# A change to a kernel

A Trainium2 kernel in raw Bass. Each change is traced through the code before it is run; then its result is given, and at the end why.

## The inputs

From the reference program:

~~~python
kernel_name = 'mk_early_fusion_d2_tok_img768_r4_1d703c'
~~~

The reference program's inputs, by name, type and shape:

~~~text
x: float32 [32, 3, 128, 128]
txt: float32 [32, 32, 192]
L0_tok_weight: float32 [192, 3, 16, 16]
L0_tok_move_bias: float32 [3]
L0_attn_Wq: float32 [192, 192]
L0_attn_bq: float32 [192]
L0_attn_Wk: float32 [192, 192]
L0_attn_bk: float32 [192]
L0_attn_Wv: float32 [192, 192]
L0_attn_bv: float32 [192]
L0_attn_Wo: float32 [192, 192]
L0_attn_bo: float32 [192]
L0_ffn_slots: float32 [64, 192]
L0_ffn_scale: float32 [64]
L0_ffn_fc1_weight: float32 [64, 192, 768]
L0_ffn_fc1_bias: float32 [64, 768]
L0_ffn_fc2_weight: float32 [64, 768, 192]
L0_ffn_fc2_bias: float32 [64, 192]
L0_ffn_norm_weight: float32 [192]
L1_attn_Wq: float32 [192, 192]
L1_attn_Wk: float32 [192, 192]
L1_attn_Wv: float32 [192, 192]
L1_ffn_Wr: float32 [192, 8]
L1_ffn_W1: float32 [8, 192, 768]
L1_ffn_b1: float32 [8, 768]
L1_ffn_W2: float32 [8, 768, 192]
L1_ffn_b2: float32 [8, 192]
~~~

## The kernel

This version passes the check below. Parts that the changes do not touch are left out, as marked.

~~~python
from contextlib import ExitStack
import itertools
import numpy as np
import concourse.bass as bass
from concourse import mybir
F32 = mybir.dt.float32
BF16 = mybir.dt.bfloat16
F32R = mybir.dt.float32r
ALU = mybir.AluOpType
ACT = mybir.ActivationFunctionType
AX = mybir.AxisListType
B = 32
T_IMG, T_TXT = 64, 32
T = T_IMG + T_TXT
D = 192
HALF = D // 2
PATCH, CIN = 16, 3
KP = CIN * PATCH * PATCH
KC = KP // 128
NH, DH = 12, 16
HH = NH // 2
HPAD = 32
HG = 128 // HPAD
NG = NH // HG
TB = T // HPAD
def head_at(r, s):
    return HH * (s // 2) + 2 * r + s % 2
NS = 64
F = 768
FC = F // 128
GS = 8
NGR = NS // GS
SC = 4
# ... lines 34 to 40 stand in the diff
NW2 = FC * NW2K
NW = 2 * NW1 + NW2
PIECE = F
DX = 4 * 64
NTILES = 55
NTOK = B * T
NX = 4
NPAIR = 2 * B
assert NTILES >= (2 * NTOK + NE * 127) // 128 and UNIT == SC * FC * D
EPS = 1e-5
UNROLL = 4
N_CLOCK = 384
def item(eng, sem, b, per=1):
    eng.wait_ge(sem, b * per + per)
def reused(eng, sem, b, depth, per=1):
    if not isinstance(b, int) or b >= depth:
        eng.wait_ge(sem, b * per - (depth - 1) * per)
def steps(eng, n, stages, unroll=UNROLL, depth=UNROLL):
    last = max(lag for _, lag in stages)
    first = -(-(last + depth) // unroll) * unroll
    for t in range(first):
        for stage, lag in stages:
            if t >= lag:
                stage(t - lag, (t - lag) % unroll)
    end = n // unroll
    with eng.Fori(first // unroll, end) as j:
        for u in range(unroll):
            for stage, lag in stages:
                stage(j * unroll + (u - lag), (u - lag) % unroll)
    for t in range(end * unroll, n + last):
        for stage, lag in stages:
            if t - lag < n:
                stage(t - lag, (t - lag) % unroll)
def few_steps(n, stages, unroll=2):
    for t in range(n + max(lag for _, lag in stages)):
        for stage, lag in stages:
            if 0 <= t - lag < n:
                stage(t - lag, (t - lag) % unroll)
class Prog:
    def __init__(self, nc):
        self.nc = nc
        self.live = []
    def phase_sem(self, name):
        s = self.nc.alloc_semaphore(name)
        self.live.append(s)
        return s
    def clear_sems(self):
        self.nc.clear_and_free_semaphores(self.live)
        self.nc.all_engine_barrier()
        self.live = []
def build(nc, A):
    with ExitStack() as ctx:
        g = Prog(nc)
        def sem(name):
            return ctx.enter_context(nc.semaphore(name))
        def sb(name, shape, dt=F32):
            return ctx.enter_context(nc.sbuf_tensor(name, shape, dt))
        g.ident = sb("ident", [128, 128])
        g.idx = sb("idx", [128, NTILES], mybir.dt.uint32)
        g.cw = sb("cw", [128, NTILES])
        g.te = sb("te", [128, NTILES], mybir.dt.int32)
        g.s_const = sem("s_const")
        g.stats = sb("stats", [T, B, 6])
# ... lines 104 to 110 stand in the diff
        g.ring = [g.flat[:, u * UNIT:(u + 1) * UNIT] for u in range(NF)]
        g.raw = g.flat[:, (NF - 2) * UNIT:NF * UNIT]
        g.h = g.flat[0:T, NF * UNIT:].rearrange("p (b d) -> p b d", d=D)
        g.s_e, g.s_hi, g.s_lo, g.s_top, g.s_b1r = (sem(n) for n in ("s_e", "s_hi", "s_lo", "s_top", "s_b1r"))
        g.s_x = [sem(f"s_x{i}") for i in range(NX)]
        g.s_add = sem("s_add")
        g.s_ring = [sem(f"s_ring{i}") for i in range(NU)]
        psum = ctx.enter_context(nc.psum_tensor("psum", [128, 8, 512], F32))
        g.ps = psum
        with ExitStack() as lists:
            def small(name, shape):
                return lists.enter_context(nc.sbuf_tensor(name, shape, F32))
            with ExitStack() as layer0:
                def small0(name, shape):
                    return layer0.enter_context(nc.sbuf_tensor(name, shape, F32))
                g.ring.append(small0("ring_last", [128, UNIT])[:, :])
                g.nw = small0("nw", [T, D])
                g.slT = small0("slT", [HALF, 2, NS])
                with ExitStack() as weights:
                    def weight(name, shape):
                        return weights.enter_context(nc.sbuf_tensor("a_" + name, shape, F32))
                    g.a0 = dict(wqk=weight("wqk", [HALF + 1, 2, 2 * D]), wv=weight("wv", [HALF + 1, 2, D]),
                                wo=weight("wo", [128, 2, D]), bo=weight("bo", [T, D]), hmask=weight("hmask", [HALF, 2]),
                                sl=weight("sl", [NS, D]), sl_scale=weight("sl_scale", [NS, 1]))
                    g.s_w0, g.s_slw = g.phase_sem("a_w"), g.phase_sem("a_slw")
                    embed(nc, A, g)
                    attention0(nc, A, g)
                soft_moe(nc, A, g)
            g.clear_sems()
            held.close()
            expert_weights(nc, g, held)
            g.lg = small("t_lg", [T, B, NE])
            g.colsum = small("t_colsum", [T, NE])
            g.iota, g.padrow = small("iota", [128, 128]), small("padrow", [128, 2])
            g.before, g.tokid = small("before", [T, T]), small("tokid", [T, B])
            g.s_rw = g.phase_sem("s_rw")
            attention1(nc, A, g)
            route(nc, A, g)
        expert_tiles(nc, A, g)
        held.close()
def layernorm_scale(eng_v, eng_s, g, s):
    st = g.stats
    mean, half_diff, var, sq = (g.lnt[:, i, :] for i in range(4))
    if eng_v is not None:
        v = eng_v
        v.tensor_tensor(mean, st[:, :, 1], st[:, :, 4], ALU.add).then_inc(s, 1)
        v.tensor_tensor(half_diff, st[:, :, 1], st[:, :, 4], ALU.subtract).then_inc(s, 1)
        v.tensor_tensor(var, st[:, :, 2], st[:, :, 5], ALU.add).then_inc(s, 1)
        v.wait_ge(s, 3)
        v.tensor_tensor(half_diff, half_diff, half_diff, ALU.mult).then_inc(s, 1)
        v.tensor_scalar(var, var, 1.0 / D, EPS, ALU.mult, ALU.add).then_inc(s, 1)
        v.wait_ge(s, 5)
        v.scalar_tensor_tensor(var, half_diff, 0.25, var, ALU.mult, ALU.add).then_inc(s, 1)
        v.wait_ge(s, 7)
        v.reciprocal(g.rstd[:, :], sq).then_inc(s, 1)
        v.wait_ge(s, 8)
        v.scalar_tensor_tensor(g.nmr[:, :], mean, -0.5, g.rstd[:, :], ALU.mult, ALU.mult).then_inc(s, 1)
        v.wait_ge(s, 9)
    if eng_s is not None:
        eng_s.wait_ge(s, 6)
        eng_s.activation(sq, var, ACT.Sqrt).then_inc(s, 1)
def expert_weights(nc, g, held):
    def halves(name, shape):
        return held.enter_context(nc.sbuf_tensor("w_" + name, shape, F32R))
    names = ("a", "b", *range(FC))
    size = {n: NW1 if n in ("a", "b") else NW2K for n in names}
    full = {n: g.flat[:, at:at + size[n]] for n, at in zip(names, itertools.accumulate(size.values(), initial=0))}
    lo = {n: halves(f"lo_{n}", [128, size[n]])[:, :] for n in ("a", "b")}
    pairs = halves("pairs", [128, 2, FC, NW2K])
    hi = {n: halves(f"hi_{n}", [128, size[n]])[:, :] for n in ("a", "b")}
    for k in range(FC):
        lo[k], hi[k] = pairs[:, 0, k, :], pairs[:, 1, k, :]
    g.w_lo = {n: lo[n].rearrange("p (e f) -> p e f", e=NE) for n in ("a", "b")}
# ... lines 184 to 190 left out
def use_order():
    pairs = [(0, 0)]
    for gr in range(NGR):
        if gr + 1 < NGR:
            pairs.append((gr + 1, 0))
        pairs.append((gr, 2))
    return [(gr, part + i) for gr, part in pairs for i in range(2)]
ORDER = use_order()
TURN = {unit: u for u, unit in enumerate(ORDER)}
def load_unit(sp, A, g, u):
    gr, part = ORDER[u]
    src = A["slot_w1"][2 * gr + part] if part < 2 else A["slot_w2"][2 * gr + part - 2]
    sp.dma_start(g.ring[u % NU], src).then_inc(g.s_ring[u % NU], 16)
def load_attention0(sp, A, g):
    w = g.a0
    sp.dma_start(w["sl"][:, :], A["slots"]).then_inc(g.s_slw, 16)
    sp.dma_start(w["sl_scale"][:, :], A["slot_scale"].unsqueeze(1)).then_inc(g.s_slw, 16)
    sp.dma_start(g.nw[:, :], A["norm_w"].unsqueeze(0).broadcast_to([T, D])).then_inc(g.s_slw, 16)
# ... lines 209 to 283 left out
            for k in range(KC):
                mm = pe.matmul(g.ps[:, 7, 0:D], ones[:, :], w_raw[:, k, :], start=(k == 0), stop=(k == KC - 1))
            mm.then_inc(s_sfps, 1)
            pe.wait_ge(s_wsign, 1)
            with pe.Fori(0, NCH) as c:
                item(pe, s_edge, c)
                for u in range(TPC):
                    pe.wait_ge(s_out, c * (2 * TPC) + 2 * (u + 1))
                    for k in range(KC):
                        mm = pe.matmul(g.ps[:, u, 0:D], x_sign[:, k, bass.ds(c * CH + u * 128, 128)],
                                       w_sign[:, k, :], start=(k == 0), stop=(k == KC - 1))
                    mm.then_inc(s_tile, 1)
        @block.vector
        def _(v):
            v.sem_inc(s_out, 2 * TPC)
            v.wait_ge(s_sfps, 1)
            v.tensor_copy(sf[:, :], g.ps[:, 7, 0:D]).then_inc(s_sf, 1)
            v.wait_ge(s_sf, 1)
            def scale_tiles(c):
                for u in range(TPC):
                    v.wait_ge(s_tile, c * TPC + u + 1)
                    for i in range(2):
                        b = c * (2 * TPC) + 2 * u + i
                        v.tensor_tensor(g.h[0:T_IMG, bass.ds(b, 1), :],
                                        g.ps[64 * i:64 * i + 64, u, 0:D].unsqueeze(1),
                                        sf[64 * i:64 * i + 64, :].unsqueeze(1), ALU.mult).then_inc(s_out, 1)
            v.wait_ge(s_txt, 16)
            with v.Fori(0, NCH) as c:
                scale_tiles(c)
                v.wait_ge(s_out, c * SPC + (SPC + 2 * TPC))
                for i in range(SPC):
                    v.bn_stats(g.stats[:, bass.ds(c * SPC + i, 1), :].rearrange("p a s -> p (a s)"),
                               g.h[:, bass.ds(c * SPC + i, 1), :].rearrange("p a d -> p (a d)")).then_inc(s_stats, 1)
            v.wait_ge(s_stats, B)
            layernorm_scale(v, None, g, s_ln)
def attention0(nc, A, g):
    with ExitStack() as ctx:
        def sem(name):
            return g.phase_sem("a_" + name)
        def sb(name, shape, dt=F32):
            return ctx.enter_context(nc.sbuf_tensor("a_" + name, shape, dt))
        wqk, wv, wo, bo, hmask, sl, sl_scale = (
            g.a0[n] for n in ("wqk", "wv", "wo", "bo", "hmask", "sl", "sl_scale"))
        xn = sb("xn", [T, 2, D])
        xT = sb("xT", [HALF + 1, 2, 2, T])
        qT = sb("qT", [HALF, 2, 2, T])
        kT = sb("kT", [HALF, 2, 2, 2, T])
        vv = sb("vv", [T, 4, NH, HPAD])
        p = sb("p", [T, 2, NH, T])
        pT = sb("pT", [T, NG, HG, T])
        oT = sb("oT", [128, 2, T])
        turned = sb("turned", [128, NG, TB, HPAD])
        recip = sb("recip", [128, NG, TB])
        packed = sb("packed", [128, TB, HG, DH])
        sl_junk = sb("sl_junk", [NS, D])
        sl_n = sb("sl_n", [NS, 4])
        mx = sb("mx", [T, 2, NH])
        s_w, s_slw = g.s_w0, g.s_slw
        s_set, s_vset = sem("set"), sem("vset")
        s_xn, s_bo, s_xTp, s_xTs, s_qp, s_kp, s_vp, s_qs, s_ks, s_vs = (
            sem(n) for n in ("xn", "bo", "xTp", "xTs", "qp", "kp", "vp", "qs", "ks", "vs"))
        s_sc, s_mx, s_sub, s_exp, s_sum = (sem(n) for n in ("sc", "mx", "sub", "exp", "sum"))
        s_pTp, s_pTs, s_oTp, s_oTs, s_op, s_res, s_st, s_ln = (
            sem(n) for n in ("pTp", "pTs", "oTp", "oTs", "op", "res", "st", "ln"))
        s_sl, s_slroot, s_slT = (sem(n) for n in ("sl", "slroot", "slT"))
        slT_ps = g.ps[0:HALF, 7, 0:2 * NS].rearrange("p (k s) -> p k s", k=2)
        bank_x = g.ps[:, 0, :]
        bank_q = g.ps[0:HALF, 1, 0:2 * T].rearrange("p (m t) -> p m t", t=T)
        bank_k = g.ps[0:HALF, 1, 2 * T:4 * T].rearrange("p (m t) -> p m t", t=T)
        bank_oT = g.ps[:, 2, 0:NG * T].rearrange("p (r t) -> p r t", t=T)
        bank_out = g.ps[0:T, 2, NG * T:NG * T + D]
        scores = g.ps[0:T, 3:6, 0:HG * T].rearrange("p r (h t) -> p r h t", t=T)
        bank_pT = [g.ps[0:T, 6 + r % 2, 0:HG * T] for r in range(NG)]
# ... lines 357 to 363 stand in the diff
            pool.memset(vv[:, :, :, :], 1.0).then_inc(s_vset, 1)
            pool.wait_ge(s_vset, 1)
            pool.memset(xT[HALF:HALF + 1, :, 1, :], 1.0).then_inc(s_set, 1)
            pool.wait_ge(s_w, 7 * 16)
            def norm_input(b, i):
                reused(pool, s_xTp, b, 2)
                pool.tensor_scalar(xn[:, i % 2, :].unsqueeze(1), g.h[:, bass.ds(b, 1), :], g.rstd[:, bass.ds(b, 1)],
                                   g.nmr[:, bass.ds(b, 1)], ALU.mult, ALU.add).then_inc(s_xn, 1)
            def add_bias(b, i):
                item(pool, s_xn, b)
                hb = g.h[:, bass.ds(b, 1), :]
                pool.tensor_tensor(hb, hb, bo[:, :].unsqueeze(1), ALU.add).then_inc(s_bo, 1)
            few_steps(B, [(norm_input, 0), (add_bias, 0)], UNROLL)
        @block.scalar
        def _(act):
            act.wait_ge(s_slw, 48)
            act.activation(sl_junk[:, :], sl[:, :], ACT.Square, accum_out=sl_n[:, 0:1]).then_inc(s_sl, 1)
            act.wait_ge(s_sl, 1)
            act.activation(sl_n[:, 1:2], sl_n[:, 0:1], ACT.Sqrt).then_inc(s_slroot, 1)
            act.wait_ge(s_vset, 1)
            act.wait_ge(s_w, 7 * 16)
            def x_copy(b, i):
                item(act, s_xTp, b)
                reused(act, s_vp, b, 2)
                act.activation(xT[0:HALF, i % 2, :, :],
                               bank_x[0:HALF, 0:2 * T].rearrange("p (k t) -> p k t", k=2), ACT.Copy).then_inc(s_xTs, 1)
            def q_copy(b, i):
                item(act, s_qp, b)
                reused(act, s_sc, b, 2)
                act.activation(qT[:, i % 2, :, :], bank_q[:, :, :], ACT.Copy).then_inc(s_qs, 1)
            def k_copy(b, i):
                item(act, s_kp, b)
                reused(act, s_sc, b, 2)
                for par in range(2):
                    ins = act.activation(kT[:, i % 2, :, par, :], bank_k[:, :, :], ACT.Copy, scale=hmask[:, par:par + 1])
                ins.then_inc(s_ks, 1)
            def v_copy(b, i):
                item(act, s_vp, b)
                reused(act, s_oTp, b, 4)
                act.activation(vv[:, i, :, 0:DH],
                               bank_x[0:T, 2 * T:2 * T + D].rearrange("p (h d) -> p h d", d=DH), ACT.Copy).then_inc(s_vs, 1)
            def exponent(b, i):
                item(act, s_sub, b)
                act.activation(p[:, i % 2, :, :], p[:, i % 2, :, :], ACT.Exp, scale=DH ** -0.5).then_inc(s_exp, 1)
            def p_copy(b, r):
                act.wait_ge(s_pTp, b * NG + r + 1)
                reused(act, s_oTp, b, 1)
                act.activation(pT[:, r, :, :], bank_pT[r].rearrange("p (h t) -> p h t", t=T), ACT.Copy).then_inc(s_pTs, 1)
            def p_copy_first(b, i):
                p_copy(b, 0)
                p_copy(b, 1)
            def p_copy_last(b, i):
                p_copy(b, 2)
            steps(act, B, [(x_copy, 0), (p_copy_first, 3), (q_copy, 1), (p_copy_last, 3), (k_copy, 1), (v_copy, 1),
                           (exponent, 2)])
            layernorm_scale(None, act, g, s_ln)
        @block.vector
        def _(v):
            def residual(b, i):
                item(v, s_op, b)
                item(v, s_bo, b)
                hb = g.h[:, bass.ds(b, 1), :]
                v.tensor_tensor(hb, bank_out.unsqueeze(1), hb, ALU.add).then_inc(s_res, 1)
                v.wait_ge(s_res, b + 1)
                v.bn_stats(g.stats[:, bass.ds(b, 1), :].rearrange("p a s -> p (a s)"),
                           hb.rearrange("p a d -> p (a d)")).then_inc(s_st, 1)
            def maximum(b, i):
                item(v, s_sc, b)
                v.tensor_reduce(mx[:, i % 2, :].rearrange("p (r h) -> p r h", r=NG), scores, AX.X, ALU.max).then_inc(s_mx, 1)
            def subtract(b, i):
                item(v, s_mx, b)
                reused(v, s_pTp, b, 2, NG)
                v.tensor_tensor(p[:, i % 2, :, :].rearrange("p (r h) t -> p r h t", r=NG), scores,
# ... lines 437 to 465 left out
        def _(pe):
            pe.wait_ge(g.s_const, 16)
            pe.wait_ge(s_sl, 4)
            for k in range(2):
                mm = pe.transpose(slT_ps[:, k, :], sl[:, k * HALF:(k + 1) * HALF], g.ident[0:NS, 0:NS])
# ... lines 471 to 502 left out
            def score(b, i):
                item(pe, s_ks, b)
                reused(pe, s_sub, b, 1)
                for hf in range(2):
                    for r in range(NG):
                        rows = slice(HPAD * r, HPAD * r + HPAD)
                        mm = pe.matmul(g.ps[0:T, 3 + r, 2 * hf * T:2 * (hf + 1) * T], qT[rows, i % 2, hf, :],
                                       kT[rows, i % 2, hf, :, :].rearrange("p a t -> p (a t)"), start=True, stop=True,
# ... lines 511 to 544 left out
def soft_moe(nc, A, g):
    with ExitStack() as ctx:
        def sb(name, shape, dt=F32):
            return ctx.enter_context(nc.sbuf_tensor("m_" + name, shape, dt))
        g.yT = sb("yT", [128, KQ, SH, B])
        g.combT = sb("combT", [128, B, T])
        dispatch(nc, A, g)
        g.y2 = sb("y2", [128, B, D])
        slot_ffn(nc, A, g)
        combine(nc, A, g)
def keep_clock(pe, g, n):
    pe.wait_ge(g.s_ring[0], 16)
    for _ in range(n):
        pe.matmul(g.ps[:, 3, 0:N_CLOCK], g.ident[:, :], g.ring[0][:, 0:N_CLOCK], start=True, stop=True)
def dispatch(nc, A, g):
# ... lines 560 to 562 left out
    with ExitStack() as ctx:
# ... lines 564 to 570 left out
        lg = sb("lg", [T, B, NS])
        dm = sb("dm", [NS, 2, CH, T])
        dT = sb("dT", [T, 2, CH, NS])
        cs = sb("cs", [T, 2, 3, CH])
        dsm = sb("dsm", [NS, 2, 3, CH])
# ... lines 576 to 588 left out
        raw = g.ps[0:T, 4:8, :].rearrange("p n (b s) -> p (n b) s", s=NS)
        b_lgT = g.ps[0:NS, 0, 0:CH * T].rearrange("p (b t) -> p b t", b=CH)
        b_dT = g.ps[0:T, 1, 0:CH * NS].rearrange("p (b s) -> p b s", b=CH)
        b_cT = g.ps[:, 2, 0:CH * T].rearrange("p (b t) -> p b t", b=CH)
        b_y = g.ps[:, 3, 0:CH * KQ * SH].rearrange("p (b k s) -> p b k s", b=CH, k=KQ)
# ... lines 594 to 596 left out
        def chunk(q):
            return slice(q * CH, (q + 1) * CH)
        @block.vector
        def _(v):
# ... lines 601 to 639 left out
            def logits(q, i):
                v.tensor_tensor(lg[:, chunk(q), :], raw[:, chunk(q), :], wide(lg_scale[:, chunk(q)], NS),
# ... lines 642 to 663 left out
            def scale_turned(q, i):
                item(v, s_dTp, q)
                reused(v, s_yp, q, 2)
                v.tensor_tensor(dT[:, i, :, :], b_dT, wide(in_scale[:, chunk(q)], NS), ALU.mult).then_inc(s_dTs, 1)
            few_steps(NQ, [(dispatch_max, 1), (logits, 0), (scale_turned, 2), (dispatch_sum, 1), (combine_sum, 1)])
        @block.gpsimd
        def _(pool):
            def combine_sub(q, i):
                item(pool, s_cmx, q)
                item(pool, s_lgT, q)
                pool.tensor_tensor(lg[:, chunk(q), :], lg[:, chunk(q), :], wide(cs[:, i, 0, :], NS),
                                   ALU.subtract).then_inc(s_csub, 1)
            def scale_c(q, i):
                item(pool, s_crs, q)
                pool.tensor_tensor(lg[:, chunk(q), :], lg[:, chunk(q), :], wide(cs[:, i, 2, :], NS),
# ... lines 679 to 684 left out
        def _(act):
# ... lines 686 to 705 left out
            def turned_copy(q, i):
                item(act, s_cTp, q)
                act.activation(g.combT[:, chunk(q), :], b_cT, ACT.Copy).then_inc(s_cTs, 1)
            def y_copy(q, i):
                item(act, s_yp, q)
                act.activation(g.yT[:, :, :, chunk(q)].rearrange("p k s b -> p b k s"), b_y,
                               ACT.Copy).then_inc(s_ys, 1)
            few_steps(NQ, [(dispatch_exp, 1), (combine_exp, 1), (turned_copy, 2), (y_copy, 3)])
        @block.tensor
        def _(pe):
            def transpose_x(q, i):
                item(pe, s_u, q, 2)
                reused(pe, s_xTs, q, 2)
                for b in range(2):
                    for k in range(2):
                        mm = pe.transpose(b_x[i % 2][:, b, k, :], u[:, q * 2 + b, k * HALF:(k + 1) * HALF],
                                          g.ident[0:T, 0:T])
                mm.then_inc(s_xTp, 1)
            def products(q, i):
                item(pe, s_xTs, q)
                for b in range(2):
                    for k in range(2):
                        mm = pe.matmul(raw[:, q * 2 + b, :], xT[:, i % 2, b, k, :], g.slT[:, k, :], start=(k == 0), stop=(k == 1))
                mm.then_inc(s_raw, 1)
            def transpose_logits(q, i):
                item(pe, s_lg, q)
                reused(pe, s_dsub, q, 1)
                for b in range(CH):
                    mm = pe.transpose(b_lgT[:, b, :], lg[:, q * CH + b, :],
                                      g.ident[0:T, 0:T])
                mm.then_inc(s_lgT, 1)
            def transpose_weights(q, i):
                item(pe, s_d, q)
                reused(pe, s_dTs, q, 1)
                for b in range(CH):
                    mm = pe.transpose(b_dT[:, b, :], dm[:, i, b, :], g.ident[0:NS, 0:NS])
                mm.then_inc(s_dTp, 1)
                item(pe, s_c, q)
                reused(pe, s_cTs, q, 1)
                for b in range(CH):
                    for r in range(2):
                        mm = pe.matmul(b_cT[64 * r:64 * r + 64, b, :], lg[:, q * CH + b, :], g.ident[0:T, 0:T],
                                       start=True, stop=True, tile_position=(0, 64 * r))
                mm.then_inc(s_cTp, 1)
            def gather(q, i):
                item(pe, s_dTs, q)
                reused(pe, s_ys, q, 1)
                for b in range(CH):
                    for k in range(KQ):
                        for r in range(2):
                            mm = pe.matmul(b_y[64 * r:64 * r + 64, b, k, :], u[:, q * CH + b, 64 * k:64 * k + 64],
                                           dT[:, i, b, SH * r:SH * (r + 1)], start=True, stop=True,
                                           tile_position=(0, 64 * r))
                mm.then_inc(s_yp, 1)
            few_steps(NP, [(transpose_x, 0), (products, 1)])
            few_steps(NQ, [(transpose_logits, 0), (transpose_weights, 2), (gather, 3)])
def slot_ffn(nc, A, g):
    with ExitStack() as ctx:
        def sem(name):
            return g.phase_sem("f_" + name)
        def sb(name, shape, dt=F32):
            return ctx.enter_context(nc.sbuf_tensor("f_" + name, shape, dt))
        NCK = 2 * FC
        N2 = F // 2
        hid = sb("hid", [128, 2, F])
        hT = sb("hT", [128, 2, NCK, 128])
        b1 = sb("b1", [128, NGR, NCK, SC])
        y2g = sb("y2g", [128, 2, 2, D])
        b2 = sb("b2", [2 * NS, D])
        s_b2w = sem("b2w")
        s_b1, s_b2, s_h1, s_hid_a, s_hid_v, s_hTp, s_hb, s_gelu, s_y2p, s_y2s = (
            sem(n) for n in ("b1", "b2", "h1", "hid_a", "hid_v", "hTp", "hb", "gelu", "y2p", "y2s"))
        s_y2 = sem("y2")
        s_put = [sem(f"put_{i}") for i in range(2)]
# ... lines 780 to 798 stand in the diff
                if part < 2:
                    sp.wait_ge(s_h1, 2 * gr + 2)
                else:
                    sp.wait_ge(s_y2p, 2 * gr + part - 1)
# ... lines 803 to 819 stand in the diff
        def _(act):
            def evacuate(gr):
                for n in range(2):
                    act.wait_ge(s_h1, 2 * gr + n + 1)
                    if gr >= 1:
                        act.wait_ge(s_hTp, 3 * gr)
                    act.activation(hid[:, 0, n * N2:(n + 1) * N2], b_h[n][0], ACT.Copy).then_inc(s_hid_a, 1)
            def gelu(gr):
                for q in range(3):
                    act.wait_ge(s_hb, 3 * gr + q + 1)
                    piece = hT[:, gr % 2, 4 * q:4 * q + 4, :]
                    act.activation(piece, piece, ACT.Gelu).then_inc(s_gelu, 1)
            evacuate(0)
            for gr in range(NGR):
                gelu(gr)
# ... lines 835 to 841 stand in the diff
                for n in range(2):
                    v.wait_ge(s_h1, 2 * gr + n + 1)
                    if gr >= 1:
                        v.wait_ge(s_hTp, 3 * gr)
                    v.tensor_copy(hid[:, 1, n * N2:(n + 1) * N2], b_h[n][1]).then_inc(s_hid_v, 1)
            def add_bias(gr):
                for q in range(3):
                    v.wait_ge(s_hTp, 3 * gr + q + 1)
                    if gr >= 2:
                        v.wait_ge(s_y2p, 2 * (gr - 1))
                    v.tensor_tensor(hT[:, gr % 2, 4 * q:4 * q + 4, :].rearrange("p k (c b) -> p k c b", c=SC),
                                    b_hT[q].rearrange("p (k c b) -> p k c b", k=4, c=SC),
                                    b1[:, gr, 4 * q:4 * q + 4, :].unsqueeze(3).broadcast_to([128, 4, SC, B]),
                                    ALU.add).then_inc(s_hb, 1)
            def y_copy(gr):
                v.wait_ge(s_y2p, 2 * gr + 2)
                if gr >= 2:
                    v.wait_ge(s_put[gr % 2], 16 * (gr // 2))
                v.tensor_copy(y2g[:, gr % 2, :, :], g.ps[:, 7, 0:2 * D].rearrange("p (r d) -> p r d", r=2)).then_inc(s_y2s, 1)
            v.wait_ge(s_b1, 16)
            evacuate(0)
            for gr in range(NGR):
                add_bias(gr)
                if gr + 1 < NGR:
                    evacuate(gr + 1)
                y_copy(gr)
        @block.tensor
        def _(pe):
            def landed(gr, part):
                u = TURN[gr, part]
                pe.wait_ge(g.s_ring[u % NU], 16 * (u // NU + 1))
                return g.ring[u % NU]
            def first(gr):
                w1 = [landed(gr, i).rearrange("p (c k f) -> p c k f", c=2, k=KQ) for i in range(2)]
                if gr >= 1:
                    pe.wait_ge(s_hid_a, 2 * gr)
                    pe.wait_ge(s_hid_v, 2 * gr)
                for n in range(2):
                    for k in range(KQ):
# ... lines 881 to 887 stand in the diff
            def turn(gr):
                pe.wait_ge(s_hid_a, 2 * gr + 2)
                pe.wait_ge(s_hid_v, 2 * gr + 2)
                for q in range(3):
                    if gr >= 1:
                        pe.wait_ge(s_hb, 3 * (gr - 1) + q + 1)
                    for m in range(4):
                        r, k = (4 * q + m) // FC, (4 * q + m) % FC
                        mm = pe.transpose(b_hT[q][:, 128 * m:128 * (m + 1)], hid[:, r, 128 * k:128 * (k + 1)], g.ident[:, :])
                    mm.then_inc(s_hTp, 1)
            def second(gr):
                for r in range(2):
                    w2 = landed(gr, 2 + r).rearrange("p (c k d) -> p c k d", c=SC, k=FC)
                    pe.wait_ge(s_gelu, 3 * gr + 2 + r)
                    if gr >= 1:
                        pe.wait_ge(s_y2s, gr)
                    for k in range(FC):
                        for c in range(SC):
                            mm = pe.matmul(b_y[r][B * c:B * (c + 1), :], hT[:, gr % 2, FC * r + k, B * c:B * (c + 1)],
                                           w2[:, c, k, :], start=(k == 0), stop=(k == FC - 1), tile_position=(0, B * c))
                    mm.then_inc(s_y2p, 1)
            first(0)
            for gr in range(NGR):
                turn(gr)
                if gr + 1 < NGR:
                    first(gr + 1)
                second(gr)
def combine(nc, A, g):
    NB = 8
    with ExitStack() as ctx:
        def sem(name):
            return g.phase_sem("c_" + name)
        s_mm, s_res, s_st, s_ln = (sem(n) for n in ("mm", "res", "st", "ln"))
        block = ctx.enter_context(nc.Block())
        @block.tensor
        def _(pe):
            for b in range(B):
                if b >= NB:
                    pe.wait_ge(s_res, b - NB + 1)
                pe.matmul(g.ps[0:T, b % NB, 0:D], g.combT[:, b, :], g.y2[:, b, :], start=True, stop=True).then_inc(s_mm, 1)
        @block.vector
        def _(v):
            for b in range(B + 1):
                if b < B:
                    v.wait_ge(s_mm, b + 1)
                    v.tensor_tensor(g.h[:, b, :], g.ps[0:T, b % NB, 0:D], g.h[:, b, :], ALU.add).then_inc(s_res, 1)
                if b >= 1:
                    v.wait_ge(s_res, b)
                    v.bn_stats(g.stats[:, b - 1, :], g.h[:, b - 1, :]).then_inc(s_st, 1)
            v.wait_ge(s_st, B)
            layernorm_scale(v, None, g, s_ln)
        @block.scalar
        def _(act):
            layernorm_scale(None, act, g, s_ln)
def attention1(nc, A, g):
    with ExitStack() as ctx:
        def sem(name):
            return g.phase_sem("b_" + name)
        def sb(name, shape, dt=F32):
            return ctx.enter_context(nc.sbuf_tensor("b_" + name, shape, dt))
        wqkv = sb("wqkv", [HALF, 2, 3 * D])
        cos = sb("cos", [T, 2 * D])
        sin = sb("sin", [T, D])
        nsin = sb("nsin", [T, D])
        mask = sb("mask", [T, T])
        xn = sb("xn", [T, 2, D])
        xT = sb("xT", [HALF, 2, 2, T])
        vv = sb("vv", [T, 4, D])
        ra = sb("ra", [T, 2, 2 * D])
        rb = sb("rb", [T, 2, 2 * D])
        qkT = sb("qkT", [HALF, 2, 4, T])
        p = sb("p", [T, 2, T])
        pT = sb("pT", [T, 2, T])
# ... lines 961 to 1165 left out
def route(nc, A, g):
    with ExitStack() as ctx:
# ... lines 1168 to 1171 left out
        iota, padrow, before, tokid = g.iota, g.padrow, g.before, g.tokid
# ... lines 1173 to 1210 left out
        def _(sp):
# ... lines 1212 to 1216 left out
            rows = A["xtab"][0:NTOK, :].rearrange("(b t) d -> t b d", t=T)
            for q in range(4):
                sp.wait_ge(s_norm, (q + 1) * B // 4)
                part = slice(q * B // 4, (q + 1) * B // 4)
                sp.dma_start(rows[:, part, 0:D], g.h[:, part, :]).then_inc(s_tab, 16)
                sp.dma_start(rows[:, part, D:DX], g.h[:, part, 2 * 64:D]).then_inc(s_tab, 16)
# ... lines 1223 to 1225 left out
        def _(pool):
# ... lines 1227 to 1237 left out
            for q in range(NP):
                pool.wait_ge(s_occ, q + 1)
                occ = info[:, q % 2, :, 0, :].bitcast(F32)
                cols = slice(PART * (q % half), PART * (q % half) + PART)
# ... lines 1242 to 1261 left out
        def _(v):
# ... lines 1263 to 1321 left out
            for q in range(NP):
                cols = slice(PART * q, PART * q + PART)
# ... lines 1324 to 1355 left out
def expert_tiles(nc, A, g):
    with ExitStack() as ctx:
# ... lines 1358 to 1371 left out
        (s_b2, s_mem, s_one, s_lo_v, s_sum, s_xTp, s_xh, s_xl, s_h1, s_r0, s_r1, s_hTp, s_hh, s_hl, s_y, s_ya, s_ys) = (
# ... lines 1373 to 1376 left out
        b_h = [g.ps[:, 1 + n, 0:N2] for n in range(2)]
# ... lines 1378 to 1414 left out
        def _(act):
            def x_copy(i, u):
                item(act, s_xTp, i)
                reused(act, s_h1, i, 1, 2)
                act.activation(x_hi[:, :, :], b_x, ACT.Copy).then_inc(s_xh, 1)
            def relu(i, u):
                reused(act, s_hTp, i, 1, 2)
                act.wait_ge(s_h1, i * 2 + 1)
                act.activation(hid[:, 0:N2], b_h[0], ACT.Relu).then_inc(s_r0, 1)
# ... lines 1424 to 1434 left out
        def _(v):
# ... lines 1436 to 1445 left out
            def relu(i, u):
                reused(v, s_hTp, i, 1, 2)
                v.wait_ge(s_h1, i * 2 + 2)
                v.tensor_scalar(hid[:, N2:F], b_h[1], 0.0, None, ALU.max).then_inc(s_r1, 1)
# ... lines 1450 to 1463 left out
            steps(v, NTILES, [(relu, 1), (x_rest, 0), (turn_rest, 1), (add_bias, 2)])
        @block.tensor
        def _(pe):
            pe.wait_ge(s_one, 1)
            pe.wait_ge(g.s_lo, n_early)
            pe.wait_ge(g.s_b1r, 32)
            regs = [pe.alloc_register(f"tile_expert{u}") for u in range(UNROLL)]
            def pick(i, u):
                pe.reg_load(regs[u], g.te[0:1, bass.ds(i, 1)])
            def expert(u):
                return pe.snap(regs[u], min_val=0, max_val=NE - 1)
            def weights(w, rows, e, cols):
                return w[0:rows, bass.ds(e, 1), cols].rearrange("p a f -> p (a f)")
            def transpose_x(i, u):
                if isinstance(i, int):
                    pe.wait_ge(s_x[u], 16 * (i // NX + 1))
                else:
                    pe.wait_ge(s_x[u], (i - u) * (16 // NX) + 16)
                reused(pe, s_xl, i, 1)
                for k in range(2):
                    mm = pe.transpose(b_x[:, k, :], xg[:, u, k * 128:(k + 1) * 128], g.ident[:, :])
                mm.then_inc(s_xTp, 1)
            def first(i, u):
                e = expert(u)
                item(pe, s_xl, i)
                terms = ((x_hi, 0, g.w_lo["a"], 128), (x_hi, 0, g.w_hi["a"], 128), (x_lo, 0, g.w_hi["a"], 128),
                         (x_hi, 1, g.w_lo["b"], 128), (x_lo, 1, g.w_hi["b"], 66))
                for n in range(2):
                    for m, (x, k, w, rows) in enumerate(terms):
                        mm = pe.matmul(b_h[n], x[0:rows, k, :], weights(w, rows, e, slice(n * N2, (n + 1) * N2)),
                                       start=(m == 0), stop=(m == len(terms) - 1))
                    mm.then_inc(s_h1, 1)
            def turn(i, u):
                item(pe, s_r0, i)
                item(pe, s_r1, i)
                reused(pe, s_hl, i, 1, 2)
                for n in range(2):
                    for k in range(3):
                        c = 3 * n + k
                        mm = pe.transpose(b_hT[n][:, k, :], hid[:, c * 128:(c + 1) * 128], g.ident[:, :])
                    mm.then_inc(s_hTp, 1)
            def second(i, u):
                if isinstance(i, int) and i == 0:
                    pe.wait_ge(g.s_lo, n_early + len(on_pool))
                    pe.wait_ge(s_lo_v, len(on_vector))
                e = expert(u)
                reused(pe, s_ya, i, 2)
                for k in range(FC):
                    pe.wait_ge(s_hl, i * 2 + k // 3 + 1)
                    pe.matmul(b_y[u % 2], h_hi[:, k, :], g.w_pairs[:, :, k, bass.ds(e, 1), :].rearrange("p two a d -> p two (a d)"),
                              start=(k == 0), stop=False)
                    mm = pe.matmul(b_y[u % 2][:, 1, :], h_lo[:, k, :], g.w_pairs[:, 1, k, bass.ds(e, 1), :].rearrange(
                        "p a d -> p (a d)"), start=False, stop=(k == FC - 1))
                mm.then_inc(s_y, 1)
            steps(pe, NTILES, [(pick, 0), (transpose_x, 0), (second, 2), (turn, 1), (first, 0)])
def lay_out(i):
    a = {k: np.asarray(v) for k, v in i.items()}
    x = a["x"]
    xs = np.zeros_like(x)
    xs[:, :, 1:, 1:] = x[:, :, :-1, :-1]
    n = 128 // PATCH
    xs = xs.reshape(B, CIN, n, PATCH, n, PATCH).transpose(3, 5, 1, 0, 2, 4).reshape(KC, 128, B * n * n)
    w = a["L0_tok_weight"].transpose(2, 3, 1, 0).reshape(KP, D)
    kw = (np.arange(KP) // CIN) % PATCH
    q = {
        "x_patches": xs,
        "txt": a["txt"],
        "tok_w": w,
        "tok_move": np.tile(a["L0_tok_move_bias"], KP // CIN).reshape(KC, 128).T,
        "tok_keep": (kw != 0).astype(np.float32).reshape(KC, 128).T,
        "ident": np.eye(128, dtype=np.float32),
        "head_mask": np.kron(np.ones((HH // 2, 1)), np.kron(np.eye(2), np.ones((DH, 1)))).astype(np.float32),
        "a0_wqk": np.concatenate([np.concatenate([a["L0_attn_Wq"], a["L0_attn_Wk"]], 1),
                                  np.concatenate([a["L0_attn_bq"], a["L0_attn_bk"]])[None]], 0),
# ... lines 1538 to 1545 stand in the diff
    q["slot_w2"] = w2.transpose(1, 0, 4, 2, 3, 5).reshape(2 * NGR, 128, UNIT)
    q["slot_b1"] = a["L0_ffn_fc1_bias"].reshape(2, NGR, SC, FC, 128).transpose(4, 1, 0, 3, 2).reshape(128, NS * FC)
    theta = np.float32(10000.0) ** (-2.0 * np.arange(D // 2, dtype=np.float32) / np.float32(D))
    angle = np.arange(T, dtype=np.float32)[:, None] * theta[None, :].astype(np.float32)
    cos, sin = np.cos(angle).astype(np.float32), np.sin(angle).astype(np.float32)
    q["rope_cos"] = np.tile(np.repeat(cos, 2, axis=1), (1, 2))
    q["rope_sin"] = np.tile(sin, (1, 2))
    q["rope_nsin"] = -q["rope_sin"]
    q["causal"] = np.where(np.tril(np.ones((T, T), bool)), 0.0, -1e30).astype(np.float32)
    q["a1_wqkv"] = np.concatenate([a["L1_attn_Wq"], a["L1_attn_Wk"], a["L1_attn_Wv"]], 1)
    q.update({"moe_wr": a["L1_ffn_Wr"], "moe_b1": a["L1_ffn_b1"], "moe_b2": a["L1_ffn_b2"]})
    w1, w2 = a["L1_ffn_W1"].transpose(1, 0, 2).reshape(D, NW1), a["L1_ffn_W2"]
    q["moe_w"] = np.concatenate([w1[:128], np.concatenate([w1[128:], w1[128:]], 0),
                                 w2.reshape(NE, FC, 128, D).transpose(2, 1, 0, 3).reshape(128, NW2)], 1)
    q["iota"] = np.tile(np.arange(128, dtype=np.float32), (128, 1))
    pad = NTOK + np.arange(128, dtype=np.float32)
    q["padrow"] = np.stack([pad, -pad], 1)
    q["before"] = np.triu(np.ones((T, T), np.float32), 1)
    q["tokid"] = (np.arange(T)[:, None] + T * np.arange(B)[None, :]).astype(np.float32)
    wo = np.zeros((2, HG, 2, DH, D), np.float32)
    heads = a["L0_attn_Wo"].reshape(NH, DH, D)
    for r in range(NG):
        for s in range(HG):
            wo[r // 2, s, r % 2] = heads[head_at(r, s)]
    q["a0_wo"] = wo.reshape(2 * 128, D)
    return {k: np.ascontiguousarray(v) for k, v in q.items()}
def declare(nc, arrays):
    A = {k: nc.dram_tensor(f"in_{k}", v.shape, mybir.dt.from_np(v.dtype), kind="ExternalInput").ap()
         for k, v in arrays.items()}
    A["out"] = nc.dram_tensor("out_h", (NTOK + 128, D), F32, kind="ExternalOutput").ap()
    A["ytab"] = nc.dram_tensor("ytab", (NS, B, D), F32, kind="Internal").ap()
    A["xtab"] = nc.dram_tensor("xtab", (NTOK + 128, DX), F32, kind="Internal").ap()
    return A
def kernel(**inputs):
    import concourse.bacc as bacc
    from concourse.bass_utils import run_bass_kernel_spmd as run
    arrays = lay_out(inputs)
    nc = bacc.Bacc("TRN2", target_bir_lowering=False, num_devices=1)
    build(nc, declare(nc, arrays))
    r = run(nc, [{f"in_{k}": v for k, v in arrays.items()}], core_ids=[0])
    return r.results[0]["out_h"][:NTOK].reshape(B, T, D)
~~~

## The check

Each version is built for the chip and then run in the instruction-level simulator with its race detector on. The run must end, and the outputs must be finite and agree with the reference within bounds. A version can fail by a data race, a semaphore race, a deadlock, NaN or inf, wrong values, a read of memory that it has not written, or a refusal by the build. The simulator fills memory that was never written with NaN and refuses most reads of bytes that still belong to an earlier tile. The race detector takes semaphore waits and drains, with what follows from them, as order. Queue order serves between TensorE's matmuls and transposes, except in the row-tile case below; on another engine it does not order a compute instruction's write after an earlier compute instruction's read, whatever the distance. It also counts as data races, when nothing orders them, two engines on one PSUM bank and 32-partition quadrant, reads included; two matmuls from different row tiles of one tiling mode into one bank and quadrant; and two Pool instructions in which different Q7 cores both read or both write the same 16 partitions, the cores being counted from each operand's start partition. A wait on an engine's compute instruction covers its earlier compute instructions. Most reads of SBUF or PSUM bytes last written under another tensor's name are refused, padding included.

## Change 1, to the kernel above

~~~diff
--- before.py
+++ after.py
@@ -34,7 +34,8 @@
 SH = NS // 2
 KQ = D // 64
 UNIT = 2 * KQ * F
-NU = 6
+NEARLY = 6
+NU = NEARLY + 1
 PER = 4
 NE = 8
 NW1, NW2K = NE * F, NE * D
@@ -104,7 +105,7 @@
         g.rstd = sb("rstd", [T, B])
         g.nmr = sb("nmr", [T, B])
         g.lnt = sb("lnt", [T, 4, B])
-        NF = NU - 1
+        NF = NEARLY - 1
         assert NW + NW2K == NF * UNIT and 4 * NW2K == B * D
         held = ExitStack()
         g.flat = held.enter_context(nc.sbuf_tensor("flat", [128, NF * UNIT + B * D], F32))
@@ -357,7 +358,7 @@
         block = ctx.enter_context(nc.Block())
         @block.sync
         def _(sp):
-            for u in range(NU):
+            for u in range(NEARLY):
                 load_unit(sp, A, g, u)
         @block.gpsimd
         def _(pool):
@@ -780,19 +781,21 @@
         b_h = [[g.ps[:, 2 * n + r, 0:N2] for r in range(2)] for n in range(2)]
         b_hT = [g.ps[:, 4 + q, :] for q in range(3)]
         b_y = [g.ps[:, 7, r * D:(r + 1) * D] for r in range(2)]
+        g.ring.append(g.y2[:, :, :].rearrange("p b d -> p (b d)")[:, 0:UNIT])
+        assert ORDER[NU * (NGR * PER // NU) - 1] == (NGR - 1, 1)
         block = ctx.enter_context(nc.Block())
         def put_last(eng, r):
             eng.wait_ge(s_y2s, NGR)
-            s0 = SH * r + SC * (NGR - 1)
-            eng.dma_start(g.y2[s0:s0 + SC, :, :], y2g[:, (NGR - 1) % 2, r, :]).then_inc(s_y2, 16)
+            eng.dma_start(g.y2[SH * r + NGR - 1:SH * (r + 1):NGR, :, :], y2g[:, (NGR - 1) % 2, r, :]).then_inc(s_y2, 16)
         @block.sync
         def _(sp):
+            load_unit(sp, A, g, NEARLY)
             sp.dma_start(b1[:, :, :, :], A["slot_b1"].rearrange("p (g k c) -> p g k c", g=NGR, k=NCK)).then_inc(s_b1, 16)
             sp.dma_start(b2[NS:2 * NS, :], A["fc2_b"]).then_inc(s_b2, 16)
-            by_group = A["ytab"].rearrange("(r s) b d -> s b r d", r=2)
+            by_group = A["ytab"].rearrange("(g r c) b d -> g c b r d", g=NGR, r=2)
             def put(gr):
                 sp.wait_ge(s_y2s, gr + 1)
-                sp.dma_start(by_group[SC * gr:SC * gr + SC].rearrange("c b r d -> (c b) r d"),
+                sp.dma_start(by_group[gr].rearrange("c b r d -> (c b) r d"),
                              y2g[:, gr % 2, :, :]).then_inc(s_put[gr % 2], 16)
             for u in range(NU, NGR * PER):
                 gr, part = ORDER[u - NU]
@@ -803,17 +806,19 @@
                 load_unit(sp, A, g, u)
                 if part == PER - 1:
                     put(gr)
+            put(NGR - 3)
             put(NGR - 2)
+            sp.wait_ge(s_h1, 2 * NGR)
             sp.wait_ge(s_put[0], 16 * NGR // 2)
             sp.wait_ge(s_put[1], 16 * (NGR // 2 - 1))
-            for r in range(2):
-                rows = slice(SH * r, SH * r + SC * (NGR - 1))
-                sp.dma_start(g.y2[rows, :, :], A["ytab"][rows, :, :]).then_inc(s_y2, 16)
+            for gr in range(NGR - 1):
+                sp.dma_start(g.y2[gr:NS:NGR, :, :], A["ytab"][GS * gr:GS * gr + GS, :, :]).then_inc(s_y2, 16)
             put_last(sp, 0)
-            sp.wait_ge(s_y2, 4 * 16)
+            sp.wait_ge(s_y2, (NGR + 1) * 16)
         @block.gpsimd
         def _(pool):
             pool.wait_ge(s_b2, 16)
+            pool.wait_ge(s_h1, 2 * NGR)
             pool.tensor_copy(g.y2[NS:2 * NS, :, :], b2[NS:2 * NS, :].unsqueeze(1).broadcast_to([NS, B, D])).then_inc(s_b2w, 1)
             pool.wait_ge(s_b2w, 1)
         @block.scalar
@@ -835,7 +840,7 @@
                 if gr + 1 < NGR:
                     evacuate(gr + 1)
             put_last(act, 1)
-            act.wait_ge(s_y2, 4 * 16)
+            act.wait_ge(s_y2, (NGR + 1) * 16)
         @block.vector
         def _(v):
             def evacuate(gr):
@@ -881,7 +886,7 @@
                         for c in range(SC):
                             for r in range(2):
                                 rows = slice(64 * r, 64 * r + 64)
-                                mm = pe.matmul(b_h[n][r][B * c:B * (c + 1), :], g.yT[rows, k, SC * gr + c, :],
+                                mm = pe.matmul(b_h[n][r][B * c:B * (c + 1), :], g.yT[rows, k, NGR * c + gr, :],
                                                w1[c // 2][rows, c % 2, k, n * N2:(n + 1) * N2],
                                                start=(k == 0), stop=(k == KQ - 1), tile_position=(64 * r, B * c))
                     mm.then_inc(s_h1, 1)
@@ -1538,8 +1543,9 @@
         "a0_wv": np.concatenate([a["L0_attn_Wv"], a["L0_attn_bv"][None]], 0),
         "a0_bo": a["L0_attn_bo"],
     }
-    q.update({"norm_w": a["L0_ffn_norm_weight"], "slots": a["L0_ffn_slots"], "slot_scale": a["L0_ffn_scale"],
-              "fc2_b": a["L0_ffn_fc2_bias"]})
+    by_place = np.arange(NS).reshape(2, NGR, SC).transpose(0, 2, 1).reshape(NS)
+    q.update({"norm_w": a["L0_ffn_norm_weight"], "slots": a["L0_ffn_slots"][by_place],
+              "slot_scale": a["L0_ffn_scale"][by_place], "fc2_b": a["L0_ffn_fc2_bias"][by_place]})
     w1 = a["L0_ffn_fc1_weight"].reshape(2, NGR, 2, 2, KQ, 64, F)
     q["slot_w1"] = w1.transpose(1, 2, 0, 5, 3, 4, 6).reshape(2 * NGR, 128, UNIT)
     w2 = a["L0_ffn_fc2_weight"].reshape(2, NGR, SC, FC, 128, D)
~~~

### Trace

1. Hunks in order.
 - Constants: `NEARLY = 6`, `NU = NEARLY + 1` = 7. This touches `g.s_ring` (now 7 semaphores), every `u % NU` and every `u // NU`.
 - `NF = NEARLY - 1` = 5, which sizes `g.flat`, `g.ring`, `g.raw` and `g.h`.
 - attention0: `range(NEARLY)` early loads.
 - slot_ffn: seventh ring slot over `g.y2`, an assert, `put_last` rows with step 8, one load at block start, new `by_group`, an extra `put(NGR - 3)`, waits on `s_h1`, seven readback DMAs, `s_y2` total 9*16, and a pool wait on `s_h1`.
 - Activation: the `s_y2` total.
 - PE `first`: `yT` index becomes `NGR * c + gr`.
 - Host: `by_place` permutes slots, scale and fc2 bias.

2. Sizes. UNIT = 2*3*768 = 4608 words. The flat part is still NF = 5 units, so `assert NW + NW2K == NF * UNIT` is unchanged, as are `g.raw` and `g.h`. The ring holds five flat slices plus `ring_last` = 6 entries when attention0 loads u = 0..5, so no index 6 is reached there. Entry 6 is `g.y2` flattened, 32*192 = 6144 words, cut to 4608, which fits. Physical SBUF does not grow.

3. Does slot 6 hold `g.y2` when first used? `g.y2 = sb("y2", ...)` is allocated before `slot_ffn`, and the append precedes the block. `load_unit(sp, A, g, NEARLY)` writes under the name y2 and PE reads it under that same tensor, so no foreign-name read occurs. PE waits `g.s_ring[6] >= 16` for u = 6. Dispatch's block ends before this one starts; its body is partly left out, but `y2` was already first written in this same block by pool and DMA.

4. ORDER by hand: u0,1 = (0,0),(0,1); 2,3 = (1,0),(1,1); 4,5 = (0,2),(0,3); 6,7 = (2,0),(2,1); 8,9 = (1,2),(1,3); 24,25 = (5,2),(5,3); 26,27 = (7,0),(7,1); 28,29 = (6,2),(6,3); 30,31 = (7,2),(7,3). The assert takes index 7*(32//7)-1 = 27, which is (7,1): true. Slot 6 carries u = 6, 13, 20 and 27, and 34 does not exist.

5. Refill order on SP. Trip u = 7: ORDER[0] = (0,0), wait `s_h1 >= 2`, slot 0, whose old content was read by `first(0)`. Trip u = 13: ORDER[6] = (2,0), wait `s_h1 >= 6`, slot 6, after `first(2)`. Trip u = 20: ORDER[13] = (2,3), wait `s_y2p >= 6`. Trip u = 27: ORDER[20] = (4,2), wait `s_y2p >= 9`, which is `second(4)` with r = 0. The last, u = 31: ORDER[24] = (5,2), wait `s_y2p >= 11`. Each wait covers the old unit's last matmul. PE's thresholds `16 * (u // NU + 1)` give 16, 32, 48, 64 for slot 6. A refill's increment follows PE's wait on the former value, so no two increments of one ring semaphore are in flight together.

6. Which puts are issued? `part == PER - 1` within ORDER[0..24] occurs at 5, 9, 13, 17 and 21: puts 0 to 4. ORDER[25] now falls outside, and the added `put(NGR - 3)` = put(5) fills the gap; put(6) follows. `s_put[0]` gets 0, 2, 4, 6 = 64 and `s_put[1]` gets 1, 3, 5 = 48. The waits are 64 and 16*3 = 48, so both are met exactly.

7. Can SP block PE? put(0) comes after the load of u = 12 and waits for `y_copy(0)`, which needs `evacuate(1)` and units up to 5. put(4) comes after u = 28 and needs units through 21. `y_copy(7)` needs `s_put[1] >= 48`, so put(5), which waits only `s_y2s >= 6`; SP's `s_h1 >= 16` stands after put(5) and put(6). put(6) needs `y_copy(6)`, which needs `evacuate(7)` and units 26 and 27, long issued. No cycle.

8. When may y2 be overwritten with results? Its last use as a ring slot is u = 27, read by `first(7)`, whose second `mm.then_inc(s_h1, 1)` brings `s_h1` to 16 = `2 * NGR`. Pool waits 16 before writing partitions 64..127 and SP waits 16 before the readback. `put_last` on both queues waits `s_y2s >= 8`, which follows from `second(7)`, issued after `first(7)`; the Trainium skill's TensorE page states that matmuls complete in program order. The DMA write of unit 27 is ordered before these through PE's ring wait. This closes the overlap on both halves.

9. Completion count: seven readbacks (gr 0..6), `put_last(sp, 0)` and `put_last(act, 1)` give 9*16 = 144, and both waits are `(NGR + 1) * 16` = 144. Only the full total is awaited, which suits the DMA page's caution against partial counts on a shared semaphore.

10. Index map. Place p = 32r + 8c + gr holds original slot 32r + 4gr + c, from reshape(2,8,4).transpose(0,2,1). `first` reads `yT` at 8c + gr on rows 64r, the same place, while `slot_w1`, `slot_b1` and `slot_w2` stay in original (r, gr, c) order: agreement. Slots, scale and fc2 bias move to places, so logits, `combT` and `b2` agree; softmax over slots does not depend on their order.

11. DRAM map. ytab row = 8gr + 4r + c from "(g r c)". Source partition 32c + b: the c stride B*D and b stride D merge in `(c b)`, giving [128, 2, 192] as in `y2g`. Readback row j = 4r + c goes to partition gr + 8j = 32r + 8c + gr: the place. For gr = 6 the partitions are 6, 14, ..., 62, eight of them, matching eight rows. `put_last` r = 0 writes 7, 15, 23, 31 with c = 0..3; r = 1 writes 39 to 63. All 64 rows are written, none twice.

12. Is a partition step of 8 legal? The SBUF page's one-row rule concerns compute engines. The DMA page takes partitions from dim 0, and here the step stands in dim 0 alone, with later dims inside the row. The partition sets are disjoint, so concurrent DMAs do not meet. The shape difference [4,32,192] against [128,192] keeps its element order c, b, d. No compute operand gained a partition step.

13. Are there other users of NU? Of the printed ones, `keep_clock` waits `s_ring[0] >= 16`, met by u = 0 and unaffected by 7. Left-out lines may contain more and are not judged.

14. Weighing: no fault was followed through to failure. The riskiest new access is unit 27 in the y2 bytes against the later result writes; `pool.wait_ge(s_h1, 2 * NGR)` and its SP twin close it. Residual doubt lies in the stepped-partition DMA at build and in unseen uses of NU. The forecast is a pass.

Verdict before the run: it passes the check (chance of passing: 87 in 100).

### Result

The version passed the check. It also gave the right result on a Trainium2 chip.

## Why change 1 passed

A near version deadlocked:

~~~text
DeadlockException: Deadlock detected!
simulate(): machine quiescent with 6 timeline(s) still parked — deadlock:
  The program has branches, so an instruction said to be still to come may never run.
  Core 0: SP is stuck at I-3646 (DMACopy, kernel.py:814): f_put_1 (Sem210) is 32 and must be >= 48. Everything found on this core that adds to it has run; SP I-3624 (DMACopy, kernel.py:798) is the last in program order.
  Core 0: DVE is stuck at I-3897 (TensorCopy, kernel.py:864): f_put_1 (Sem210) is 32 and must be >= 48. Everything found on this core that adds to it has run; SP I-3624 (DMACopy, kernel.py:798) is the last in program order.
[cut]
~~~

From that version to this one:

~~~diff
--- before.py
+++ after.py
@@ -807,4 +807,5 @@
                 if part == PER - 1:
                     put(gr)
+            put(NGR - 3)
             put(NGR - 2)
             sp.wait_ge(s_h1, 2 * NGR)
~~~

The place easiest to break is the count of puts. SP issues `put(gr)` only when the unit being replaced, `ORDER[u - NU]`, has `part == PER - 1`. With `NU` = 7 the loop ends at u = 31, which replaces `ORDER[24]` = (5,2). With six slots it ended at `ORDER[25]` = (5,3), which issued `put(5)`. The loop now issues puts 0 to 4, and `put(NGR - 3)` supplies put 5.

The near version lacks only that line. Puts 1 and 3 leave `f_put_1` at 32, as its message says. Two waits ask for 48: SP's `sp.wait_ge(s_put[1], 16 * (NGR // 2 - 1))`, met at the first readback DMA, and DVE's `y_copy(7)`, `16 * (gr // 2)` with gr = 7. The message adds that everything found that adds to the semaphore has run, so neither can proceed. The rule comes from code and message: a wait needs enough increments. Here puts 1, 3 and 5 give 48.

The other risk is unit 27, whose bytes lie in `g.y2`. Pool and SP both wait `s_h1` at `2 * NGR` = 16, after `first(7)` has read it, before results go there. A version without those waits is not run.

The trace in hindsight. The forecast was right, and by the real cause. Step 6 decided it: puts 0 to 4 from the loop, then `put(5)` and `put(6)`, giving 64 and 48 against waits of 64 and 48. Step 7 names the `y_copy(7)` wait on which DVE stuck in the near version.

Step 13 is false in a side remark: "Are there other users of NU? Of the printed ones, `keep_clock`". Of the ring, that function names only `g.s_ring[0]` and `g.ring[0]`; it does not use `NU`.

The result settles step 14's doubt about the stepped-partition DMA: it built, passed, and gave the right result on a chip. It also leaves no sign of harm from unseen uses of `NU`. Step 3 rested partly on left-out dispatch lines.

To carry over. When a ring gains a slot and a loop over refills also issues other work, recount that work from the loop's last replaced unit, and compare each semaphore's total with every wait on it.
